# A change to a kernel

A Trainium2 kernel in raw Bass. Each change is traced through the code before it is run; then its result is given, and at the end why.

## The inputs

From the reference program:

~~~python
kernel_name = 'mk_decoder_preln_d2_seqx_r8_c7dfa6'
~~~

The reference program's inputs, by name, type and shape:

~~~text
x: float32 [32, 64, 128]
ctx_1024: float32 [32, 64, 128]
L0_attn_w_qkv: float32 [384, 128]
L0_attn_b_qkv: float32 [384]
L0_attn_ln_gamma: float32 [128]
L0_attn_ln_beta: float32 [128]
L0_xattn_w_q: float32 [128, 128]
L0_xattn_b_q: float32 [128]
L0_xattn_w_k: float32 [32, 128]
L0_xattn_b_k: float32 [32]
L0_xattn_w_v: float32 [32, 128]
L0_xattn_b_v: float32 [32]
L0_xattn_w_o: float32 [128, 128]
L0_xattn_b_o: float32 [128]
L0_ffn_gate_w: float32 [8, 128]
L0_ffn_lb_bias: float32 [8]
L0_ffn_expert_gate_w: float32 [8, 64, 128]
L0_ffn_expert_up_w: float32 [8, 64, 128]
L0_ffn_expert_down_w: float32 [8, 128, 64]
L0_ffn_shared_gate_w: float32 [128, 128]
L0_ffn_shared_up_w: float32 [128, 128]
L0_ffn_shared_down_w: float32 [128, 128]
L1_attn_Wkqv: float32 [16, 128, 264]
L1_attn_bkqv: float32 [16, 264]
L1_attn_Wp: float32 [128, 128]
L1_attn_bp: float32 [128]
L1_xattn_Wq: float32 [128, 128]
L1_xattn_bq: float32 [128]
L1_xattn_Wk: float32 [128, 128]
L1_xattn_bk: float32 [128]
L1_xattn_Wv: float32 [128, 128]
L1_xattn_bv: float32 [128]
L1_xattn_Wo: float32 [128, 128]
L1_xattn_bo: float32 [128]
L1_xattn_w1: float32 [64, 3]
L1_xattn_b1: float32 [64]
L1_xattn_w2: float32 [64, 64]
L1_xattn_b2: float32 [64]
L1_xattn_w3: float32 [1, 64]
L1_xattn_b3: float32 [1]
L1_ffn_w1: float32 [512, 128]
L1_ffn_conv_w: float32 [512, 1, 3]
L1_ffn_conv_b: float32 [512]
L1_ffn_w2: float32 [128, 512]
~~~

## The kernel

This version passes the check below. Parts that the changes do not touch are left out, as marked.

~~~python
from collections import namedtuple
from contextlib import ExitStack
import numpy as np
import concourse.bass as bass
from concourse import mybir
F32 = mybir.dt.float32
BF16 = mybir.dt.bfloat16
I32 = mybir.dt.int32
ALU = mybir.AluOpType
ACT = mybir.ActivationFunctionType
AX = mybir.AxisListType
B, S, D = 32, 64, 128
H, DH = 16, 8
P = 128
TILES = B * S // P
PAIRS = TILES // 2
TOK = 2 * P
PB = TOK // S
G = 4
HG = H // G
UNIT = 2 * HG * S
# ... lines 22 to 29 left out
PACKS = {
# ... lines 31 to 35 left out
    "D": [("D_wqT", H * D), ("D_wkT", H * D), ("D_wv", D), ("D_bq", H), ("D_bk", H), ("D_bv", D),
          ("D_wo", D), ("D_bo", D), ("D_causal", S)],
# ... lines 38 to 45 left out
    def __init__(self, sem, base=0):
        self.sem, self.base = sem, base
    def at(self, n):
        return self.base + (max(n, 0) if isinstance(n, int) else n)
def offsets():
    at, width = {}, {}
# ... lines 52 to 59 left out
def build(nc, x_in, ctx_in, packs_in, out):
    at, width = offsets()
    with ExitStack() as ctx:
        def sb(name, shape, dt=F32):
            return ctx.enter_context(nc.sbuf_tensor(name, shape, dt))
# ... lines 65 to 83 left out
        def w(name, rows=P):
            pack, o, n = at[name]
            return wt[pack][0:rows, o:o + n]
# ... lines 87 to 99 left out
        qT = sb("qT", [P, TOK])
# ... lines 101 to 120 left out
        big = sb("big", [P, TILES * H * S])
        kept = big[:].rearrange("p (t c) -> p t c", t=TILES)
        maps = big[:, FC * B * S:FC * B * S + H * D]
        hidden = big[:, 0:FC * B * S].rearrange("p (k n) -> p k n", k=FC)
        ksum = sb("ksum", [P, PB])
        bk64 = sb("bk64", [P, 1])
        ksb = sb("ksb", [P, PB, H])
        squares = sb("squares", [P, G, UNIT])
        esums = sb("esums", [P, 2, 2, H])
        feat = sb("feat", [P, 3, 2, H])
# ... lines 131 to 134 left out
        logt = sb("logt", [P, 2, H])
# ... lines 136 to 173 left out
        psT = [ctx.enter_context(nc.psum_tensor(f"psT{i}", [P, 512], F32)) for i in range(2)]
        psO = ctx.enter_context(nc.psum_tensor("psO", [P, 512], F32))
        psV = ctx.enter_context(nc.psum_tensor("psV", [P, 512], F32))
        tokensT = [xT, headsT]
        scorebank = [psS[0], psS[1], None]
        psK = ctx.enter_context(nc.psum_tensor("psK", [P, 512], F32))
        psQ = ctx.enter_context(nc.psum_tensor("psQ", [P, 512], F32))
        scorebank[2] = psQ
        hiddenbank = [psS[0], psS[1], psQ, psT[0], psT[1]]
        maskbank = [psS[0], psS[1], psT[0], psT[1]]
        downbank = [psV, psQ]
        psTb = [t[:, :].bitcast(BF16) for t in psT]
# ... lines 186 to 233 left out
        def pe_tokens_transposed(pe, a, j):
            n, s = a.n, a.s
            pe.wait_ge(n.normed.sem, n.normed.at(2 * j + 2))
            if a.wide:
                pe.wait_ge(s.q.sem, s.q.at(H * j))
            else:
                pe.wait_ge(s.k.sem, s.k.at(HG * j))
            if a is E1:
                pe.wait_ge(e.ksum.sem, e.ksum.at(j))
            for t in range(2):
                last = nc.tensor.transpose(psK[:, t * P:(t + 1) * P], xn[:, t, :], ident)
            last.then_inc(n.xT_ps.sem, 1)
        def pe_queries(pe, a, j):
            s = a.s
            pe.wait_ge(s.xT.sem, s.xT.at(j + 1))
            if a.wide:
                pe.wait_ge(s.pT.sem, s.pT.at(G * (j - 1)))
                pe.wait_ge(s.row.sem, s.row.at(j))
                for t in range(2):
                    o = psT[0][:, t * H:(t + 1) * H]
                    nc.tensor.matmul(o, xT[:, t * P:(t + 1) * P], rowq[:], start=True, stop=False)
                    last = nc.tensor.matmul(o, ones[:], biasprod[:], start=False, stop=True)
                last.then_inc(s.row_ps.sem, 1)
                return
            nc.tensor.matmul(psK[:, 0:TOK], w(a.w + "_wq"), xT[:], start=True, stop=True)
            if a.cross:
                pe.wait_ge(s.ctx.sem, s.ctx.at(16 * j + 16))
            nc.tensor.matmul(psK[:, TOK:2 * TOK], w(a.w + "_wk"), (cT if a.cross else xT)[:], start=True,
                             stop=True).then_inc(s.k_ps.sem, 1)
        def pe_front(pe, a, j):
            if a.queries:
                pe_tokens_transposed(pe, a, j)
                pe_queries(pe, a, j)
        def pe_value_projection(pe, a, j):
# ... lines 268 to 273 left out
            for b in range(PB):
                for e in range(2):
                    last = nc.tensor.matmul(psV[64 * e:64 * e + 64, b * 64:b * 64 + 64], (vT if a.cross else xT)[:, b * S:(b + 1) * S],
                                            w(a.w + "_wv")[:, 64 * e:64 * e + 64], start=True, stop=True)
            last.then_inc(s.v_ps.sem, 1)
        def act_tokens(act, a, j):
            n, s = a.n, a.s
            act.wait_ge(n.xT_ps.sem, n.xT_ps.at(j + 1))
            act.wait_ge(a.projected[0].sem, a.projected[0].at(a.projected[1] * j))
            if a.affine:
                nc.scalar.activation(xT[:], psK[:, 0:TOK], ACT.Identity, bias=w("beta"), scale=w("gamma")).then_inc(s.xT.sem, 1)
            else:
                nc.scalar.activation(xT[:], psK[:, 0:TOK], ACT.Copy).then_inc(s.xT.sem, 1)
        def act_queries(act, a, j, units=range(G)):
            s = a.s
            if isinstance(j, int) and j == 0:
                act.wait_ge(kb[a.st].sem, kb[a.st].at(2))
            act.wait_ge(s.k_ps.sem, s.k_ps.at(j + 1))
            for g in units:
# ... lines 293 to 301 stand in the diff
            act.wait_ge(s.scores.sem, s.scores.at(G * j))
            for h in range(HG):
                nc.scalar.activation(kx[:, h, :], psK[:, TOK:2 * TOK], ACT.Identity, bias=keybias[:, h:h + 1],
                                     scale=w("headmask")[:, h:h + 1]).then_inc(s.k.sem, 1)
        def dve_values(dve, a, j):
            s = a.s
            dve.wait_ge(s.v_ps.sem, s.v_ps.at(j + 1))
            dve.wait_ge(s.pv.sem, s.pv.at(G * j))
            v = psV[:, 0:PB * 64].rearrange("p (b q d) -> p b q d", b=PB, d=DH)
            bias = w(a.w + "_bv").rearrange("p (e q d) -> p e q d", e=2, d=DH)
            for e in range(2):
                r = slice(64 * e, 64 * e + 64)
                nc.vector.tensor_tensor(vbd[r, :, :, e, 0:DH], v[r, :, :, :], bc(bias[r, e, :, :], 1, PB),
                                        ALU.add).then_inc(s.v.sem, 1)
        def pe_scores(pe, a, j, units):
            s = a.s
            pe.wait_ge(s.q.sem, s.q.at(G * j + units[-1] + 1))
            pe.wait_ge(s.k.sem, s.k.at(HG * j + HG))
            pe.wait_ge(s.shift.sem, s.shift.at(G * j + max(units[-1] - 2, 0)))
            for g in units:
                for b in range(PB):
                    o = 64 * (b % 2)
                    last = nc.tensor.matmul(scorebank[g % 3][o:o + 64, (b // 2) * 256:(b // 2) * 256 + 256],
                                            qx[:, g, b * S:(b + 1) * S], kx[:, :, b * S:(b + 1) * S], start=True, stop=True)
                    if b == PB - 1:
                        last.then_inc(s.scores.sem, 1)
        def dve_rowmax(dve, a, j, g):
            s = a.s
            if a is E1 and g == 0:
                dve.wait_ge(e.kept.sem, e.kept.at(j))
            dve.wait_ge(s.scores.sem, s.scores.at(G * j + g + 1))
            nc.vector.tensor_reduce(rowmax[:, g, :, :].rearrange("p t h -> p (t h)"),
                                    scorebank[g % 3][:, :].rearrange("p (r m) -> p r m", m=S), AX.X, ALU.max).then_inc(s.rowmax.sem, 1)
        def dve_shift(dve, a, j, g):
            s = a.s
            dve.wait_ge(s.rowmax.sem, s.rowmax.at(G * j + g + 1))
            dve.wait_ge(s.exp.sem, s.exp.at(G * j + g - 3))
            if a is E1:
                dve.wait_ge(e_stored[g].sem, e_stored[g].at(16 * j))
            nc.vector.tensor_tensor(shifted[:, g, :].rearrange("p (r m) -> p r m", m=S),
                                    scorebank[g % 3][:, :].rearrange("p (r m) -> p r m", m=S),
                                    bc(rowmax[:, g, :, :].rearrange("p t h -> p (t h)"), 2, S), ALU.subtract).then_inc(s.shift.sem, 1)
        def act_exp(act, a, j, g):
            s = a.s
            act.wait_ge(s.shift.sem, s.shift.at(G * j + g + 1))
            if a is E2:
                nc.scalar.activation(tempered[:, g, :], tempered[:, g, :], ACT.Exp, scale=a.scale).then_inc(s.exp.sem, 1)
                return
            if a is E1:
                act.wait_ge(e.z.sem, e.z.at(G * j + g - 3))
                act.wait_ge(e.sq.sem, e.sq.at(G * j + g - 3))
            else:
                act.wait_ge(s.tr.sem, s.tr.at(G * j + g - 3))
            nc.scalar.activation(probs[:, g, :], shifted[:, g, :], ACT.Exp, scale=a.scale).then_inc(s.exp.sem, 1)
        def pe_transpose(pe, a, j, g):
            s = a.s
            pe.wait_ge(s.exp.sem, s.exp.at(G * j + g + 1))
            for k in range(4):
                last = nc.tensor.transpose(psT[a.tbank(g)][:, k * P:(k + 1) * P], a.p[:, g, k * P:(k + 1) * P], ident)
            last.then_inc(s.tr.sem, 1)
        def act_probsT(act, a, j, g):
            s = a.s
            act.wait_ge(s.tr.sem, s.tr.at(G * j + g + 1))
            nc.scalar.activation(probsT[:, g % 2, :, :].rearrange("p k n -> p (k n)"), psT[a.tbank(g)][:, :],
                                 ACT.Copy).then_inc(s.pT.sem, 1)
        def pe_values(pe, a, j, g):
            s = a.s
            if g == 0:
                pe.wait_ge(s.v.sem, s.v.at(2 * j + 2))
                pe.wait_ge(s.heads.sem, s.heads.at(j))
            pe.wait_ge(s.pT.sem, s.pT.at(G * j + g + 1))
            for t in range(2):
                for q in range(2):
                    hp = 2 * g + q
                    for b in range(2):
                        last = nc.tensor.matmul(O[64 * b:64 * b + 64, t, 2 * hp:2 * hp + 2, :],
                                                probsT[:, g % 2, 2 * t + q, 64 * b:64 * b + 64],
                                                vbd[:, 2 * t + b, hp, :, :], start=True, stop=True)
            last.then_inc(s.pv.sem, 1)
# ... lines 381 to 401 left out
        def pe_headsT(pe, a, j, more=True):
# ... lines 403 to 405 left out
            for t in range(2):
                last = nc.tensor.transpose(psV[:, TOK + t * P:TOK + (t + 1) * P], heads[:, t, :], ident)
            last.then_inc(s.headsT_ps.sem, 1)
        def pe_out(pe, a, j):
            s = a.s
            pe.wait_ge(s.headsT.sem, s.headsT.at(j + 1))
            for t in range(2):
                o = psV[:, TOK + t * D:TOK + (t + 1) * D]
                nc.tensor.matmul(o, headsT[:, t * P:(t + 1) * P], w(a.w + "_wo"), start=True, stop=False)
                last = nc.tensor.matmul(o, ones[0:1, 0:P], w(a.w + "_bo")[0:1, :], start=False, stop=True)
            last.then_inc(s.out_ps.sem, 1)
        def act_headsT(act, a, j):
# ... lines 418 to 420 left out
            nc.scalar.activation(headsT[:], psV[:, TOK:2 * TOK], ACT.Copy).then_inc(s.headsT.sem, 1)
        def dve_residual(dve, a, j):
            s = a.s
            if a.out_proj:
                dve.wait_ge(s.out_ps.sem, s.out_ps.at(j + 1))
                add = psV[:, TOK:2 * TOK].rearrange("p (t d) -> p t d", t=2)
# ... lines 427 to 430 left out
        slots = [psK[:, 0:TOK], psQ[:, 0:TOK], psT[1][:, 0:TOK]]
        def maps_dve(dve):
            nc.vector.tensor_tensor(biasprod[:], w("D_bq"), w("D_bk"), ALU.mult).then_inc(d.maps.sem, 1)
            dve.wait_ge(d.maps_ps.sem, d.maps_ps.at(1))
            nc.vector.tensor_copy(rowq[:], psV[:, 0:H]).then_inc(d.maps.sem, 1)
            nc.vector.tensor_copy(colq[:], psV[:, H:2 * H]).then_inc(d.maps.sem, 1)
        def maps_pe(pe):
            if "C" in STAGES:
                pe.wait_ge(c.res.sem, c.res.at(PAIRS))
            for h in range(H):
                col = slice(h * D, (h + 1) * D)
                nc.tensor.matmul(psV[:, h:h + 1], w("D_wqT")[:, col], w("D_bk")[:, h:h + 1], start=True, stop=True)
                last = nc.tensor.matmul(psV[:, H + h:H + h + 1], w("D_wkT")[:, col], w("D_bq")[:, h:h + 1], start=True, stop=True)
# ... lines 444 to 461 left out
        def pe_wide_scores(pe, a, j, g):
            s = a.s
            for h in range(HG * g, HG * g + HG):
# ... lines 465 to 469 left out
                for b in range(PB):
                    o, c = 64 * (b % 2), (b // 2) * 256 + (h % HG) * S
                    last = nc.tensor.matmul(psS[g % 2][o:o + 64, c:c + S], qh[:, h % 3, b * S:(b + 1) * S],
                                            xT[:, b * S:(b + 1) * S], start=True, stop=True)
                last.then_inc(s.scores.sem, 1)
        def act_wide_queries(act, a, j, heads_):
            s = a.s
            for h in heads_:
                act.wait_ge(s.q_ps.sem, s.q_ps.at(H * j + h + 1))
                act.wait_ge(s.scores.sem, s.scores.at(H * j + h - 2))
                nc.scalar.activation(qh[:, h % 3, :], slots[h % 3], ACT.Identity, bias=colq[:, h:h + 1]).then_inc(s.q.sem, 1)
        def act_rowterm(act, a, j):
# ... lines 482 to 484 left out
            nc.scalar.activation(rowterm[:].rearrange("p t h -> p (t h)"), psT[0][:, 0:2 * H], ACT.Copy).then_inc(s.row.sem, 1)
        def pool_cmask(pool, a, j):
            s = a.s
            pool.wait_ge(s.row.sem, s.row.at(j + 1))
            for g in range(G):
                pool.wait_ge(s.masked.sem, s.masked.at(G * j + g - 1))
                nc.gpsimd.tensor_tensor(cmask[:, g % 2, :].rearrange("p (t h m) -> p t h m", t=2, m=S),
                                        bc(bc(w("D_causal"), 1, HG), 1, 2),
                                        bc(rowterm[:, :, HG * g:HG * g + HG], 3, S), ALU.add).then_inc(s.cmask.sem, 1)
        def dve_wide_softmax(dve, a, j, g):
            s = a.s
            sh = shifted[:, g, :].rearrange("p (r m) -> p r m", m=S)
            mx = rowmax[:, g, :, :].rearrange("p t h -> p (t h)")
            dve.wait_ge(s.scores.sem, s.scores.at(H * j + HG * g + HG))
            dve.wait_ge(s.cmask.sem, s.cmask.at(G * j + g + 1))
            dve.wait_ge(s.exp.sem, s.exp.at(G * j + g - 3))
            nc.vector.tensor_tensor(shifted[:, g, :], psS[g % 2][:, :], cmask[:, g % 2, :], ALU.add).then_inc(s.masked.sem, 1)
            dve.wait_ge(s.masked.sem, s.masked.at(G * j + g + 1))
            nc.vector.tensor_reduce(mx, sh, AX.X, ALU.max).then_inc(s.rowmax.sem, 1)
            dve.wait_ge(s.rowmax.sem, s.rowmax.at(G * j + g + 1))
            nc.vector.tensor_tensor(sh, sh, bc(mx, 2, S), ALU.subtract).then_inc(s.shift.sem, 1)
# ... lines 506 to 511 stand in the diff
            nc.vector.scalar_tensor_tensor(out=ksb[:], in0=bc(ksum[:], 2, H), scalar=bk64[:], in1=bc(w("E_headblk"), 1, PB),
                                           op0=ALU.add, op1=ALU.mult).then_inc(e.ksb.sem, 1)
# ... lines 514 to 529 stand in the diff
            act.wait_ge(s.exp.sem, s.exp.at(G * j + g + 1))
            act.wait_ge(e.z2.sem, e.z2.at(G * j + g - 3))
            nc.scalar.activation(squares[:, g, :], probs[:, g, :], ACT.Square).then_inc(e.sq.sem, 1)
        def dve_sums(dve, a, j, g):
            s = a.s
            h4 = slice(HG * g, HG * g + HG)
            if g == 0:
                dve.wait_ge(e.var.sem, e.var.at(j))
            dve.wait_ge(s.exp.sem, s.exp.at(G * j + g + 1))
            nc.vector.tensor_reduce(esums[:, 0, :, h4], probs[:, g, :].rearrange("p (t h m) -> p t h m", t=2, m=S), AX.X,
                                    ALU.add).then_inc(e.z.sem, 1)
            dve.wait_ge(e.sq.sem, e.sq.at(G * j + g + 1))
            nc.vector.tensor_reduce(esums[:, 1, :, h4], squares[:, g, :].rearrange("p (t h m) -> p t h m", t=2, m=S), AX.X,
                                    ALU.add).then_inc(e.z2.sem, 1)
        def dve_keep(dve, a, j):
            dve.wait_ge(a.s.rowmax.sem, a.s.rowmax.at(G * j + G))
            dve.wait_ge(e.feat_ps.sem, e.feat_ps.at(j))
            nc.vector.tensor_scalar(feat[:, 1, :, :].rearrange("p t (g h) -> p t g h", h=HG),
                                    rowmax[:].rearrange("p g t h -> p t g h"), 1.0, None, ALU.mult).then_inc(e.kept.sem, 1)
        def dve_kept_softmax(dve, a, j, g):
            s = a.s
            dve.wait_ge(e_stored[g].sem, e_stored[g].at(16 * j + 16))
            dve.wait_ge(e.over_t.sem, e.over_t.at(j + 1))
            dve.wait_ge(s.tr.sem, s.tr.at(G * j + g - 3))
            nc.vector.tensor_tensor(tempered[:, g, :].rearrange("p (t h m) -> p t h m", t=2, m=S),
                                    kept[:, bass.ds(2 * j, 2), g * 256:(g + 1) * 256].rearrange("p t (h m) -> p t h m", m=S),
                                    bc(half_over_t[:, :, HG * g:HG * g + HG], 3, S), ALU.mult).then_inc(s.shift.sem, 1)
        def dve_variance(dve, j, step):
# ... lines 558 to 565 left out
            else:
                dve.wait_ge(e.v.sem, e.v.at(3 * j + 3))
                dve.wait_ge(e.feat_ps.sem, e.feat_ps.at(j))
                nc.vector.tensor_scalar(feat[:, 2, :, :], z2, 1.0 / S, 1.0 / (S - 1), ALU.subtract, ALU.mult).then_inc(e.var.sem, 1)
        def dve_features(dve, j):
            dve.wait_ge(e.feat_ps.sem, e.feat_ps.at(j + 1))
            dve.wait_ge(e.h_ps.sem, e.h_ps.at(2 * j))
            nc.vector.tensor_copy(feats[:], psT[1][0:3, 0:PB * H]).then_inc(e.feats.sem, 1)
        def dve_log_t(dve, j):
            dve.wait_ge(e.logt_ps.sem, e.logt_ps.at(j + 1))
            dve.wait_ge(e.inv_t.sem, e.inv_t.at(j))
            nc.vector.tensor_scalar(logt[:], psT[1][:, 0:2 * H].rearrange("p (t h) -> p t h", h=H), w("E_b3"),
                                    float(np.log(0.1)), ALU.add, ALU.max).then_inc(e.logt.sem, 1)
            dve.wait_ge(e.logt.sem, e.logt.at(j + 1))
            nc.vector.tensor_scalar(logt[:], logt[:], float(np.log(10.0)), None, ALU.min).then_inc(e.clipped.sem, 1)
        def dve_over_t(dve, j):
            dve.wait_ge(e.inv_t.sem, e.inv_t.at(j + 1))
            dve.wait_ge(E2.s.shift.sem, E2.s.shift.at(G * j))
            nc.vector.tensor_scalar(half_over_t[:], over_t[:], 0.5, None, ALU.mult).then_inc(e.over_t.sem, 1)
        def pe_features(pe, j):
# ... lines 586 to 591 stand in the diff
                                            feat[:, f, :, :].rearrange("p t h -> p (t h)"), start=(f == 0), stop=(f == 2))
            last.then_inc(e.feat_ps.sem, 1)
        def pe_network(pe, j, layer):
            if layer == 0:
                pe.wait_ge(e.feats.sem, e.feats.at(j + 1))
                nc.tensor.matmul(psT[1][:, 0:PB * H], w("E_w1", 3), feats[:], start=True, stop=True).then_inc(e.h_ps.sem, 1)
            elif layer == 1:
                pe.wait_ge(e.h.sem, e.h.at(2 * j + 1))
                nc.tensor.matmul(psT[1][:, 0:PB * H], w("E_w2"), hid1[:], start=True, stop=True).then_inc(e.h_ps.sem, 1)
            else:
                pe.wait_ge(e.h.sem, e.h.at(2 * j + 2))
                for b in range(2):
                    last = nc.tensor.matmul(psT[1][64 * b:64 * b + 64, 0:2 * H], w("E_w3"), hid2[:, b * 2 * H:(b + 1) * 2 * H],
                                            start=True, stop=True)
                last.then_inc(e.logt_ps.sem, 1)
        def act_network(act, j):
            act.wait_ge(e.h_ps.sem, e.h_ps.at(2 * j + 1))
            nc.scalar.activation(hid1[:], psT[1][:, 0:PB * H], ACT.Gelu, bias=w("E_b1")).then_inc(e.h.sem, 1)
            act.wait_ge(e.h_ps.sem, e.h_ps.at(2 * j + 2))
            act.wait_ge(e.logt_ps.sem, e.logt_ps.at(j))
            nc.scalar.activation(hid2[:], psT[1][:, 0:PB * H], ACT.Gelu, bias=w("E_b2")).then_inc(e.h.sem, 1)
        def act_inverse_t(act, j):
            act.wait_ge(e.clipped.sem, e.clipped.at(j + 1))
            act.wait_ge(e.over_t.sem, e.over_t.at(j))
            nc.scalar.activation(over_t[:], logt[:], ACT.Exp, scale=-1.0).then_inc(e.inv_t.sem, 1)
        def pe_hidden_tokens(pe, j):
            pe.wait_ge(cn.normed.sem, cn.normed.at(2 * j + 2))
            pe.wait_ge(c.xT.sem, c.xT.at(j))
            for t in range(2):
                last = nc.tensor.transpose(psK[:, t * P:(t + 1) * P], xn[:, t, :], ident)
# ... lines 622 to 635 left out
        def act_hidden_tokens(act, j, odd):
            act.wait_ge(cn.xT_ps.sem, cn.xT_ps.at(j + 1))
            act.wait_ge(c.gate_up.sem, c.gate_up.at(FC * (j - 1)))
            nc.scalar.activation(tokensT[odd][:], psK[:, 0:TOK], ACT.Copy).then_inc(c.xT.sem, 1)
# ... lines 640 to 698 left out
        def pe_choices(pe, j):
            pe.wait_ge(c.selp.sem, c.selp.at(j + 1))
            pe.wait_ge(c.selT.sem, c.selT.at(j))
            for t in range(2):
                last = nc.tensor.transpose(psK[0:E8, t * P:(t + 1) * P], selp[:, t, :], ident)
# ... lines 704 to 774 left out
        def pe_tokens(pe, j):
            pe.wait_ge(f.xq.sem, f.xq.at(2 * j + 2))
            pe.wait_ge(f.xs.sem, f.xs.at(3 * j))
            for t in range(2):
                last = nc.tensor.transpose(psK[:, t * P:(t + 1) * P], xi[:, t, :], ident)
            last.then_inc(fn.xT_ps.sem, 1)
        def act_shifts(act, j):
            act.wait_ge(fn.xT_ps.sem, fn.xT_ps.at(j + 1))
            act.wait_ge(f.h_ps.sem, f.h_ps.at(2 * j))
            src = psK[:, 0:TOK].rearrange("p (b m) -> p b m", m=S)
            for k in range(3):
                dst = xs[:, k, :].rearrange("p (b m) -> p b m", m=S)
                lo, hi = max(1 - k, 0), S - max(k - 1, 0)
# ... lines 788 to 820 left out
        def pe_second(pe, j, t):
# ... lines 822 to 828 left out
            for k in range(HC):
                last = nc.tensor.matmul(psV[:, t * D:(t + 1) * D], hT[:, t, k * P:(k + 1) * P], w2q[:, k * D:(k + 1) * D],
# ... lines 831 to 837 left out
        def dve_second_residual(dve, j, t):
# ... lines 839 to 842 left out
            nc.vector.scalar_tensor_tensor(out=tile, in0=psV[:, t * D:(t + 1) * D], scalar=outstep[:, t:t + 1], in1=tile,
                                           op0=ALU.mult, op1=ALU.add).then_inc(f.res.sem, 1)
        def dve_norm_stats(dve, a, j):
            n = a.n0 if a.affine else a.n
            norm_stats(dve, n, j, tile_of(x, j), a.n.rstd, j)
# ... lines 848 to 851 left out
        def dve_norm_apply(dve, a, j):
            norm_apply(dve, a.n, j, (lambda t: xm[:, t, :]) if a.affine else tile_of(x, j), xn, a.n.xT_ps, j)
        def dve_norm(dve, a, j):
            dve_norm_stats(dve, a, j)
            if a.affine:
                dve_norm_plain(dve, a, j)
            dve_norm_apply(dve, a, j)
# ... lines 859 to 872 left out
        def tempered_sync(sp):
            def step(i):
                if within(i, 0, PAIRS - 1):
                    sp.wait_ge(E1.s.k_ps.sem, E1.s.k_ps.at(i + 1))
                    sp.dma_start(cT[:], ctx_in[:, bass.ds((i + 1) * TOK, TOK)]).then_inc(E1.s.ctx.sem, 16)
                if within(i, 0, PAIRS):
                    sp.wait_ge(E2.s.v_ps.sem, E2.s.v_ps.at(i))
                    sp.dma_start(vT[:], ctx_in[:, bass.ds(i * TOK, TOK)]).then_inc(E2.s.vctx.sem, 16)
# ... lines 881 to 893 left out
        def over_bodies(eng, step, ahead=2):
# ... lines 895 to 897 left out
            for i in range(PAIRS - ahead, PAIRS):
                step(i, tokens=False, scores=i < PAIRS - 1)
        def attention_pe(pe, a):
            def step(i, before=True, tokens=True, scores=True):
                before = before and a.out_proj
                queries, tokens = scores and a.queries, tokens and a.queries
                if before:
                    pe_headsT(pe, a, i - 1)
                if queries:
                    pe_scores(pe, a, i + 1, (0,))
                pe_transpose(pe, a, i, 0)
                if before:
                    pe_out(pe, a, i - 1)
                if queries:
                    pe_scores(pe, a, i + 1, (1,))
                pe_transpose(pe, a, i, 1)
                if queries:
                    pe_scores(pe, a, i + 1, (2,))
                if scores:
                    pe_value_projection(pe, a, i + 1)
                if tokens:
                    pe_tokens_transposed(pe, a, i + 2)
                pe_values(pe, a, i, 0)
                if queries:
                    pe_scores(pe, a, i + 1, (3,))
                if tokens:
                    pe_queries(pe, a, i + 2)
                pe_transpose(pe, a, i, 2)
                pe_values(pe, a, i, 1)
                pe_transpose(pe, a, i, 3)
                pe_values(pe, a, i, 2)
                pe_values(pe, a, i, 3)
            def wide_step(i, before=True, tokens=True, scores=True):
# ... lines 931 to 934 left out
                for g in range(G):
                    pe_transpose(pe, a, i, g)
                    if before and g == 1:
                        pe_out(pe, a, i - 1)
# ... lines 939 to 944 left out
                    if tokens and g == 3:
                        pe_tokens_transposed(pe, a, i + 2)
                    pe_values(pe, a, i, g)
                if tokens:
                    pe_queries(pe, a, i + 2)
# ... lines 950 to 957 left out
            elif a.queries:
                pe_scores(pe, a, 0, (0, 1, 2))
                pe_scores(pe, a, 0, (3,))
# ... lines 961 to 963 left out
            if a.out_proj:
                pe_headsT(pe, a, PAIRS - 1, more=False)
                pe_out(pe, a, PAIRS - 1)
        def attention_act(act, a):
            def front(i):
                if a.queries:
                    act_tokens(act, a, i)
                    if a.wide:
                        act_rowterm(act, a, i)
                    else:
                        act_queries(act, a, i)
                        act_keys(act, a, i)
            def step(i, before=True, tokens=True, scores=True):
                tokens = tokens and a.queries
                if before and a.out_proj:
                    act_headsT(act, a, i - 1)
                act_probsT(act, a, i, 0)
                act_probsT(act, a, i, 1)
                if tokens:
                    act_tokens(act, a, i + 2)
                if scores:
                    act_exp(act, a, i + 1, 0)
                if tokens:
                    act_queries(act, a, i + 2, (0, 1))
                act_probsT(act, a, i, 2)
                act_probsT(act, a, i, 3)
                if tokens:
                    act_keys(act, a, i + 2)
                    act_queries(act, a, i + 2, (2, 3))
                if scores:
                    act_exp(act, a, i + 1, 1)
                    act_exp(act, a, i + 1, 2)
                    act_exp(act, a, i + 1, 3)
            def wide_step(i, before=True, tokens=True, scores=True):
                for g in range(G):
                    if scores:
                        act_wide_queries(act, a, i + 1, range(HG * g, HG * g + 2))
                    act_probsT(act, a, i, g)
                    if before and g == 1:
                        act_headsT(act, a, i - 1)
                    if scores:
                        act_wide_queries(act, a, i + 1, range(HG * g + 2, HG * g + 3))
                        if g:
                            act_exp(act, a, i + 1, g - 1)
                        act_wide_queries(act, a, i + 1, range(HG * g + 3, HG * g + HG))
                if tokens:
                    front(i + 2)
                if scores:
                    act_exp(act, a, i + 1, 3)
# ... lines 1013 to 1017 left out
            for g in range(G):
                if g == 3:
                    front(1)
                act_exp(act, a, 0, g)
# ... lines 1022 to 1024 left out
        def bias_copies(dve, a):
            nc.vector.tensor_scalar(querybias[:], w("groupmask"), w(a.w + "_bq"), None, ALU.mult).then_inc(kb[a.st].sem, 1)
            nc.vector.tensor_scalar(keybias[:], w("headmask"), w(a.w + "_bk"), None, ALU.mult).then_inc(kb[a.st].sem, 1)
        def attention_dve(dve, a):
            def softmax(i, after_first, after_second, residual):
# ... lines 1030 to 1036 left out
                elif a.queries:
# ... lines 1038 to 1040 left out
                    dve_shift(dve, a, i, 0)
                    after_first()
                    dve_rowmax(dve, a, i, 2)
                    dve_shift(dve, a, i, 1)
                    dve_rowmax(dve, a, i, 3)
                    dve_shift(dve, a, i, 2)
                    after_second()
                    dve_shift(dve, a, i, 3)
                else:
                    dve_kept_softmax(dve, a, i, 0)
                    after_first()
                    dve_kept_softmax(dve, a, i, 1)
                    dve_kept_softmax(dve, a, i, 2)
                    dve_kept_softmax(dve, a, i, 3)
            def step(i, before=True, tokens=True, scores=True):
                tokens = tokens and a.queries
# ... lines 1057 to 1059 left out
                def after_first():
                    if tokens and a.affine:
                        dve_norm_plain(dve, a, i + 3)
                    elif tokens and a.wide:
                        dve_norm_apply(dve, a, i + 2)
                    if not a.queries:
                        residual(i - 1)
                def after_second():
                    if tokens and not a.wide:
                        dve_norm_apply(dve, a, i + 3)
                    if a.wide:
                        residual(i - 1)
                if tokens:
                    dve_norm_stats(dve, a, i + (2 if a.wide else 3))
# ... lines 1074 to 1106 left out
            if a.wide:
                pool.wait_ge(loads["D"].sem, loads["D"].at(16))
                pool_norm(pool, a, 0)
                pool_norm(pool, a, 1)
                over_pairs(pool, wide_step, PAIRS - 2)
                pool_cmask(pool, a, PAIRS - 2)
                pool_cmask(pool, a, PAIRS - 1)
            else:
                over_pairs(pool, step, PAIRS)
        def within(i, lo, hi):
            return lo <= i < hi if isinstance(i, int) else True
        def over_tempered(eng, step, last=PAIRS - 2):
            for i in range(3):
                step(i)
            with eng.Fori(3, last) as i:
                step(i)
            for i in range(last, PAIRS + 3):
                step(i)
# ... lines 1125 to 1168 stand in the diff
            over_tempered(pe, step)
        def tempered_act(act):
            def step(i):
                first, mlp, second, output = within(i, 0, PAIRS), within(i, 1, PAIRS + 1), within(i, 2, PAIRS + 2), within(i, 3, PAIRS + 3)
                tokens = within(i, 0, PAIRS - 1)
                def unit(g):
                    if first:
                        act_exp(act, E1, i, g)
                        act_squares(act, E1, i, g)
# ... lines 1178 to 1260 stand in the diff
            dve_keysum(dve, E1, 0)
            over_tempered(dve, step)
            dve.wait_ge(E2.s.res.sem, E2.s.res.at(PAIRS))
        def over_twos(eng, step):
            step(0, 0)
            step(1, 1)
            with eng.Fori(1, PAIRS // 2 - 1) as i:
                step(2 * i, 0)
                step(2 * i + 1, 1)
            step(PAIRS - 2, 0)
            step(PAIRS - 1, 1, more=False)
        def experts_pe(pe):
            def hidden_step(j, odd, more=True):
                pe_router(pe, j, odd)
                pe_hidden(pe, j, odd, (0, 1))
                if more:
                    pe_hidden_tokens(pe, j + 1)
                pe_hidden(pe, j, odd, (2, 3, 4))
# ... lines 1279 to 1291 left out
        def experts_act(act):
# ... lines 1293 to 1297 left out
            def choices_copy(j):
                act.wait_ge(c.sel_ps.sem, c.sel_ps.at(j + 1))
                act.wait_ge(c.mask_ps.sem, c.mask_ps.at(4 * j))
                nc.scalar.activation(selT[:], psK[0:E8, 0:TOK], ACT.Copy).then_inc(c.selT.sem, 1)
# ... lines 1302 to 1306 left out
        def experts_dve(dve):
            def hidden_step(j, norm=True):
                dve_logits(dve, j)
                dve_hidden(dve, j, (0, 1, 2))
                if norm:
# ... lines 1312 to 1322 left out
            hidden_step(PAIRS - 2, norm=False)
            hidden_step(PAIRS - 1, norm=False)
# ... lines 1325 to 1372 left out
        def convolved_dve(dve):
# ... lines 1374 to 1377 left out
            def step(i, norm=True):
                dve_bias(dve, i + 1, 0)
                dve_second_residual(dve, i, 0)
                if norm:
# ... lines 1382 to 1394 left out
            step(PAIRS - 3, norm=False)
            step(PAIRS - 2, norm=False)
# ... lines 1397 to 1403 left out
        E1 = attention("E1", wst="E", cross=True, values=False, out_proj=False)
        E2 = attention("E2", wst="E", cross=True, queries=False, scale=1.0, guard=True)
        e = sems("E", "q bk64 ksum ksb mean_ps mean sq z z2 kept var feat_ps feats h_ps h logt_ps logt clipped inv_t over_t v "
# ... lines 1407 to 1410 left out
        mapbank = [psS[0], psS[1], psT[0], psT[1]]
# ... lines 1412 to 1462 left out
        def _(dve):
            dve.wait_ge(load.x.sem, load.x.at(16))
            dve.wait_ge(init.pool.sem, init.pool.at(6))
            for p in STAGES:
# ... lines 1467 to 1475 left out
                elif p == "E":
                    nc.vector.tensor_scalar(bk64[:], w("E_bk"), float(S), None, ALU.mult).then_inc(e.bk64.sem, 1)
# ... lines 1478 to 1499 left out
def layouts(i):
# ... lines 1501 to 1546 left out
    c.update({
# ... lines 1548 to 1551 left out
        "D_causal": np.where(np.arange(S)[None, :] <= (r % S)[:, None], 0.0, -1e30).astype(f),
    })
    featsel = np.zeros((P, 2, 3, 3), f)
    for b in range(2):
        for n, v in enumerate((1 / S / DH ** 0.5, 1 / S / DH ** 0.5, 1 / S)):
# ... lines 1557 to 1568 left out
def kernel(**inputs):
# ... lines 1570 to 1574 left out
    arrays = {
        "x_tiles": np.ascontiguousarray(i["x"].reshape(TILES, P, D).transpose(1, 0, 2).reshape(P, TILES * D)),
        "ctx_T": np.ascontiguousarray(i["ctx_1024"].reshape(B * S, D).T),
# ... lines 1578 to 1586 left out
    return got.reshape(P, TILES, D).transpose(1, 0, 2).reshape(B, S, D)
~~~

## The check

Each version is built for the chip and then run in the instruction-level simulator with its race detector on. The run must end, and the outputs must be finite and agree with the reference within bounds. A version can fail by a data race, a semaphore race, a deadlock, NaN or inf, wrong values, a read of memory that it has not written, or a refusal by the build. The simulator fills memory that was never written with NaN and refuses most reads of bytes that still belong to an earlier tile.

## Change 1, to the kernel above

~~~diff
--- before.py
+++ after.py
@@ -293,9 +293,9 @@
                 act.wait_ge(s.scores.sem, s.scores.at(G * j + g - 3))
                 nc.scalar.activation(qx[:, g, :], psK[:, 0:TOK], ACT.Identity, bias=querybias[:, g:g + 1],
                                      scale=w("groupmask")[:, g:g + 1]).then_inc(s.q.sem, 1)
-            if a is E1:
-                act.wait_ge(e.mean_ps.sem, e.mean_ps.at(j))
-                nc.scalar.activation(qT[:], psK[:, 0:TOK], ACT.Identity, bias=w(a.w + "_bq")).then_inc(e.q.sem, 1)
+        def act_plain_queries(act, a, j):
+            act.wait_ge(e.mean_ps.sem, e.mean_ps.at(j))
+            nc.scalar.activation(qT[:], psK[:, 0:TOK], ACT.Identity, bias=w(a.w + "_bq")).then_inc(e.q.sem, 1)
         def act_keys(act, a, j):
             s = a.s
             act.wait_ge(s.k_ps.sem, s.k_ps.at(j + 1))
@@ -506,6 +506,7 @@
         def dve_keysum(dve, a, j):
             s = a.s
             dve.wait_ge(s.k.sem, s.k.at(HG * j + HG))
+            dve.wait_ge(e.q.sem, e.q.at(j + 1))
             nc.vector.tensor_reduce(ksum[:], psK[:, TOK:2 * TOK].rearrange("p (b m) -> p b m", m=S), AX.X, ALU.add).then_inc(e.ksum.sem, 1)
             dve.wait_ge(e.ksum.sem, e.ksum.at(j + 1))
             dve.wait_ge(e.mean_ps.sem, e.mean_ps.at(j))
@@ -514,16 +515,16 @@
         def pe_means(pe, a, j):
             pe.wait_ge(e.ksb.sem, e.ksb.at(j + 1))
             pe.wait_ge(e.q.sem, e.q.at(j + 1))
-            pe.wait_ge(e.logt.sem, e.logt.at(j))
+            pe.wait_ge(E2.s.v.sem, E2.s.v.at(2 * (j - 1)))
             for b in range(PB):
                 o = 64 * (b % 2)
-                last = nc.tensor.matmul(psT[1][o:o + 64, (b // 2) * H:(b // 2 + 1) * H], qT[:, b * S:(b + 1) * S], ksb[:, b, :],
+                last = nc.tensor.matmul(psV[o:o + 64, (b // 2) * H:(b // 2 + 1) * H], qT[:, b * S:(b + 1) * S], ksb[:, b, :],
                                         start=True, stop=True)
             last.then_inc(e.mean_ps.sem, 1)
         def dve_means(dve, a, j):
             dve.wait_ge(e.mean_ps.sem, e.mean_ps.at(j + 1))
             dve.wait_ge(e.feat_ps.sem, e.feat_ps.at(j))
-            nc.vector.tensor_scalar(feat[:, 0, :, :], psT[1][:, 0:2 * H].rearrange("p (t h) -> p t h", h=H),
+            nc.vector.tensor_scalar(feat[:, 0, :, :], psV[:, 0:2 * H].rearrange("p (t h) -> p t h", h=H),
                                     1.0 / S, None, ALU.mult).then_inc(e.mean.sem, 1)
         def act_squares(act, a, j, g):
             s = a.s
@@ -586,6 +587,7 @@
             pe.wait_ge(e.var.sem, e.var.at(j + 1))
             pe.wait_ge(e.kept.sem, e.kept.at(j + 1))
             pe.wait_ge(e.mean.sem, e.mean.at(j + 1))
+            pe.wait_ge(e.logt.sem, e.logt.at(j))
             for b in range(2):
                 for f in range(3):
                     last = nc.tensor.matmul(psT[1][0:3, b * 2 * H:(b + 1) * 2 * H], w("E_featsel")[:, 9 * b + 3 * f:9 * b + 3 * f + 3],
@@ -1125,44 +1127,48 @@
         def tempered_pe(pe):
             def step(i):
                 first, mlp, second, output = within(i, 0, PAIRS), within(i, 1, PAIRS + 1), within(i, 2, PAIRS + 2), within(i, 3, PAIRS + 3)
+                tokens = within(i, 0, PAIRS - 1)
                 if first:
                     pe_scores(pe, E1, i, (0,))
+                if tokens:
+                    pe_tokens_transposed(pe, E1, i + 1)
                 if output:
                     pe_headsT(pe, E2, i - 3, more=within(i, 3, PAIRS + 2))
-                if mlp:
-                    pe_features(pe, i - 1)
                 if first:
                     pe_scores(pe, E1, i, (1,))
-                if output:
-                    pe_out(pe, E2, i - 3)
-                if second:
-                    pe_transpose(pe, E2, i - 2, 0)
+                if tokens:
+                    pe_queries(pe, E1, i + 1)
                 if first:
                     pe_scores(pe, E1, i, (2,))
                 if mlp:
+                    pe_features(pe, i - 1)
+                if output:
+                    pe_out(pe, E2, i - 3)
+                if first:
+                    pe_means(pe, E1, i)
+                if second:
+                    pe_transpose(pe, E2, i - 2, 0)
+                if mlp:
+                    if first:
+                        pe.wait_ge(e.mean.sem, e.mean.at(i + 1))
                     pe_value_projection(pe, E2, i - 1)
-                    pe_network(pe, i - 1, 0)
+                if first:
+                    pe_scores(pe, E1, i, (3,))
                 if second:
                     pe_values(pe, E2, i - 2, 0)
                     pe_transpose(pe, E2, i - 2, 1)
-                if first:
-                    pe_scores(pe, E1, i, (3,))
-                if within(i, 0, PAIRS - 1):
-                    pe_tokens_transposed(pe, E1, i + 1)
+                if mlp:
+                    pe_network(pe, i - 1, 0)
+                if second:
+                    pe_values(pe, E2, i - 2, 1)
+                    pe_transpose(pe, E2, i - 2, 2)
                 if mlp:
                     pe_network(pe, i - 1, 1)
                 if second:
-                    pe_values(pe, E2, i - 2, 1)
-                    pe_transpose(pe, E2, i - 2, 2)
-                if within(i, 0, PAIRS - 1):
-                    pe_queries(pe, E1, i + 1)
+                    pe_values(pe, E2, i - 2, 2)
+                    pe_transpose(pe, E2, i - 2, 3)
                 if mlp:
                     pe_network(pe, i - 1, 2)
-                if second:
-                    pe_values(pe, E2, i - 2, 2)
-                    pe_transpose(pe, E2, i - 2, 3)
-                if first:
-                    pe_means(pe, E1, i)
                 if second:
                     pe_values(pe, E2, i - 2, 3)
             pe_front(pe, E1, 0)
@@ -1178,83 +1184,103 @@
                 if second:
                     act_exp(act, E2, i - 2, 0)
                     act_exp(act, E2, i - 2, 1)
+                if tokens:
+                    act_tokens(act, E1, i + 1)
                 if output:
                     act_headsT(act, E2, i - 3)
+                if tokens:
+                    act_queries(act, E1, i + 1, (0, 1))
                 if second:
                     act_probsT(act, E2, i - 2, 0)
-                    act_exp(act, E2, i - 2, 2)
-                    act_exp(act, E2, i - 2, 3)
-                    act_probsT(act, E2, i - 2, 1)
                 unit(0)
                 if tokens:
-                    act_tokens(act, E1, i + 1)
+                    act_queries(act, E1, i + 1, (2,))
+                    act_keys(act, E1, i + 1)
+                    act_queries(act, E1, i + 1, (3,))
+                    act_plain_queries(act, E1, i + 1)
+                if second:
+                    act_exp(act, E2, i - 2, 2)
+                    act_probsT(act, E2, i - 2, 1)
+                unit(1)
+                if second:
+                    act_exp(act, E2, i - 2, 3)
                 if mlp:
                     act_network(act, i - 1)
                 if second:
                     act_probsT(act, E2, i - 2, 2)
-                if tokens:
-                    act_queries(act, E1, i + 1)
-                    act_keys(act, E1, i + 1)
-                if mlp:
-                    act_inverse_t(act, i - 1)
-                unit(1)
                 unit(2)
                 if second:
                     act_probsT(act, E2, i - 2, 3)
                 unit(3)
+                if mlp:
+                    act_inverse_t(act, i - 1)
             act_tokens(act, E1, 0)
             act_queries(act, E1, 0)
+            act_plain_queries(act, E1, 0)
             act_keys(act, E1, 0)
             over_tempered(act, step)
         def tempered_dve(dve):
             def step(i):
                 first, mlp, second, output = within(i, 0, PAIRS), within(i, 1, PAIRS + 1), within(i, 2, PAIRS + 2), within(i, 3, PAIRS + 3)
                 norm = within(i, 0, PAIRS - 2)
-                for k in range(4):
+                def temper(g):
                     if second:
-                        dve_kept_softmax(dve, E2, i - 2, k)
+                        dve_kept_softmax(dve, E2, i - 2, g)
+                def variance(k):
                     if mlp:
                         dve_variance(dve, i - 1, k)
-                if norm:
-                    dve_norm_stats(dve, E1, i + 2)
+                temper(0)
+                variance(0)
+                temper(1)
+                variance(1)
                 if first:
                     dve_rowmax(dve, E1, i, 0)
+                variance(2)
+                if first:
                     dve_rowmax(dve, E1, i, 1)
+                variance(3)
+                if first:
+                    dve_shift(dve, E1, i, 0)
                 if output:
                     dve_residual(dve, E2, i - 3)
                 if first:
-                    dve_shift(dve, E1, i, 0)
-                if mlp:
-                    dve_features(dve, i - 1)
+                    dve_means(dve, E1, i)
+                temper(2)
                 if first:
                     dve_rowmax(dve, E1, i, 2)
                     dve_shift(dve, E1, i, 1)
-                if norm:
-                    dve_norm_apply(dve, E1, i + 2)
+                temper(3)
                 if first:
                     dve_sums(dve, E1, i, 0)
                     dve_rowmax(dve, E1, i, 3)
                     dve_shift(dve, E1, i, 2)
+                if mlp:
+                    dve_features(dve, i - 1)
+                if first:
                     dve_shift(dve, E1, i, 3)
+                if norm:
+                    dve_norm_stats(dve, E1, i + 2)
+                if first:
+                    dve_sums(dve, E1, i, 1)
+                if norm:
+                    dve_norm_apply(dve, E1, i + 2)
+                if first:
+                    dve_sums(dve, E1, i, 2)
                 if mlp:
                     dve_log_t(dve, i - 1)
-                    dve_over_t(dve, i - 1)
                 if first:
-                    dve_sums(dve, E1, i, 1)
-                    dve_means(dve, E1, i)
-                if within(i, 0, PAIRS - 1):
-                    dve_keysum(dve, E1, i + 1)
-                if first:
-                    dve_sums(dve, E1, i, 2)
+                    dve_sums(dve, E1, i, 3)
+                    dve_keep(dve, E1, i)
                 if second:
                     dve_reciprocal(dve, E2, i - 2)
                 if mlp:
                     dve_values(dve, E2, i - 1)
                 if second:
                     dve_heads(dve, E2, i - 2)
-                if first:
-                    dve_sums(dve, E1, i, 3)
-                    dve_keep(dve, E1, i)
+                if mlp:
+                    dve_over_t(dve, i - 1)
+                if within(i, 0, PAIRS - 1):
+                    dve_keysum(dve, E1, i + 1)
             bias_copies(dve, E1)
             dve_norm(dve, E1, 0)
             dve_norm(dve, E1, 1)
~~~

### Trace

1. The diff, in order.
 - `act_queries`: the `qT` activation (reads psK 0:256, counts `e.q`) becomes `act_plain_queries`.
 - `dve_keysum`: gains a wait on `e.q` at j+1 before reading psK 256:512.
 - `pe_means`: the output moves from psT[1] 0:32 to psV 0:32; the wait on `e.logt` at j is replaced by `E2.s.v` at 2*(j-1).
 - `dve_means`: reads psV 0:32.
 - `pe_features`: gains `e.logt` at j.
 - `tempered_pe`: reordered; a wait on `e.mean` at i+1 precedes `pe_value_projection` when `first` holds.
 - `tempered_act`, `tempered_dve`: reordered; `act_plain_queries` is called in the prologue and in the step.

2. Sizes. TILES = 32*64/128 = 16, PAIRS = 8, TOK = 256, PB = 4. psV is one [128, 512] fp32 bank. Its users in this stage are the value projection (0:256), `dve_values` (0:256), headsT and out (256:512), `act_headsT` and `dve_residual` (256:512), and now the means (0:32).

3. `qT` and psK. In the prologue ACT runs queries, plain queries, then keys; in the step it runs keys, query 3, then plain. Can PE overwrite psK before plain reads it? `pe_tokens_transposed` for j waits `e.ksum.at(j)`, that is, `dve_keysum(j-1)`, which now waits `e.q.at(j)`. That wait also keeps DVE's psK read apart from ACT's plain read of the same bank. Overwriting `qT` is covered by `act.wait_ge(e.mean_ps.sem, e.mean_ps.at(j))`: pair 1 needs mean_ps 1, given by `pe_means(0)` earlier in PE step 0. Ordered.

4. The removed `e.logt` wait in means. psT[1] is next written by `pe_features(j)`, which now waits logt j. At step i, j = i-1, so logt must be i-1, supplied by `dve_log_t(i-2)` in step i-1. The features matmul also waits mean j+1. psT[1] no longer holds the means, and `dve_features` precedes network 0 through `e.feats`. No hazard is left there.

5. psV 0:32 against values. `pe_means(i)` waits v at 2*(i-1): projections 0 to i-2 consumed, two increments each. At i=0 the bound clamps to 0, at i=1 it is 0, at i=3 it is 4. Step i-1 projected i-2, so the count is exact. The next projection waits mean i+1, after `dve_means(i)` has read. The overlapping bytes are protected both ways.

6. Deadlock, step 0. PE scores 0, tokens(1) (k 4, ksum 1 from prologue keysum), scores 1, then queries(1), which needs xT 2 from `act_tokens(1)`; ACT reaches that first. `act_queries` units 0 and 1 for j=1 need scores 1 and 2, issued already. Scores 2 follow; means(0) needs ksb 1 and q 1. Scores 3 needs shift 1. `act_keys(1)` needs scores 4, and no PE instruction before scores 3 needs those keys.

7. Deadlock, middle step i=3. PE features(2) needs var and kept from earlier DVE work. Means(3) needs ksb 4 from the end of DVE step 2. Transpose(1,0) needs E2's first exp, at the head of ACT. DVE residual(0) needs out_ps 1, issued before means; `dve_means(3)` follows it. Network 0 needs feats, which comes after `dve_sums` 0 and rowmax 3; between them these depend on scores 4 and ACT unit 0, earlier on PE and ACT. Values 1 needs probsT 1, after temper 2 and its exp. ACT's two network layers meet PE network 0 and 1 in order. `act_inverse_t` at ACT's end needs `dve_log_t`, whose predecessor sums 2 needs ACT unit 2, earlier. `dve_over_t` comes after it. No cycle among printed lines; waits in lines 268-273 and 403-405 are unseen.

8. Last steps: i=8 has no `first`, so neither the means nor the mean wait is issued; i=10 has only `output`. Counts stay consistent.

9. psV as a bank. Is every pair of accesses by two engines ordered? `act_headsT` against `pe_out`: `pe_out` waits headsT j+1, so ACT has finished. `dve_residual(i-3)` against the PE instruction after `pe_out(i-3)` is the remaining pair. PE now issues:
 `pe_out(pe, E2, i - 3)` then `pe_means(pe, E1, i)`.
 The first ends with `last.then_inc(s.out_ps.sem, 1)`; DVE then waits out_ps at j+1 and reads `add = psV[:, TOK:2 * TOK]`.

10. Which waits stand in `pe_means(3)`? ksb 4: from `dve_keysum(3)`, the last thing of DVE step 2. q 4: ACT step 2. v 4: `dve_values(1)`, DVE step 2. All are events of step 2. `dve_residual(E2, 0)` is in DVE step 3, after four temper and variance pieces, two rowmaxes and shift 0. None of the three waits implies it, and `E2.s.res` is not named in `pe_means`, printed whole.

11. Thus at i=3, once `pe_out(0)` completes, PE writes psV partitions 0-127 columns 0:32 with four matmuls while DVE may be reading psV columns 256:512 of the same partitions. The bytes are disjoint. The Trainium skill's page on PSUM states that a TensorE write and a VectorE access in one bank and quadrant collide even at disjoint columns, and that ordering must be by bank, not address. The means cover both 64-row halves, hence all four quadrants.

12. Does a later line close it? The `e.mean.at(i+1)` wait before the value projection orders the residual before the projection, since DVE produces mean after the residual. But it stands behind `pe_means` on PE, and so cannot hold the means. In the old order the means went to psT[1], and the next psV writer after `pe_out` was the value projection, whose waits are unseen. The pair is new here and recurs for i = 3 to 7.

13. Accumulation state: `start=True` on the means clears bits in psV, but each out group has closed with `stop=True` before it, and the means do not accumulate. Values are otherwise unaffected.

14. Weighing. No printed cycle, unwritten read or illegal operand appears. The fault expected first is the unordered PE write of psV by `pe_means(3)` beside DVE's residual read of psV in step 3: a PSUM bank conflict, reported as a data race. The doubt left is whether the detector treats disjoint columns of one bank as a conflict; the check counts bank conflicts among the accesses that must be ordered.

Verdict before the run: it fails with a data race (chance of passing: 14 in 100).

### Result

The version failed with a data race.

~~~text
PsumBankConflict: PSUM bank conflict (core 0): DVE READ(psV) and the earlier PE WRITE(psV) both use PSUM bank 5, partitions 0-31, and nothing orders them: the earlier instruction is PE instruction #2928 and engine DVE is only synchronized with PE instructions through #2925.
Prior Instruction I-7516 :  PE Matmult out=[dt.float32@psV_set+16:[[512, 64], [1, 16]]] in=[dt.float32@ksb_set+32:[[64, 128], [1, 16]], dt.float32@qT_set+128:[[256, 128], [1, 64]]] start_tensor_calc=True stop_tensor_calc=True tile_size=(128, 64) tile_position=(0, 0) 
Current Instruction I-3912 : DVE TensorTensor out=[dt.float32@x_set:R[DVE_tmp_3921][[2048, 128], [1, 256]]] in=[dt.float32@psV_set+256:[[512, 128], [1, 256]], dt.float32@x_set:R[DVE_tmp_3921][[2048, 128], [1, 256]]] op=AluOpType.add  update:S[res]++1
~~~

## Trying a fix

Steps 10 and 11 found it. PE #2928 is the b=2 matmul of `pe_means` (psV+16, qT+128, ksb+32); the DVE read is `dve_residual` at psV+256, bank 5, synchronized only through #2925. The means must wait for `E2.s.res` of pair j-3, count j-2.

~~~diff
--- before.py
+++ after.py
@@ -517,4 +517,5 @@
             pe.wait_ge(e.q.sem, e.q.at(j + 1))
             pe.wait_ge(E2.s.v.sem, E2.s.v.at(2 * (j - 1)))
+            pe.wait_ge(E2.s.res.sem, E2.s.res.at(j - 2))
             for b in range(PB):
                 o = 64 * (b % 2)
~~~

In step 3, residual 0 raises `res` to 1, which is j-2, before the means write psV; earlier pairs clamp to 0. `pe_out` already stands before the means, and DVE needs only scores 0 and 1 and earlier work to reach the residual, so no cycle appears. The last steps have no means. What remains is a second conflict hidden so far, or a wait in a left-out line that closes a cycle. Chance of passing: 87 in 100.

The patched version passed the check.

The run confirms that waiting for `E2.s.res` at j-2 closes the pair, with no deadlock; the patched version was not run on a chip. It cures the fault and keeps the change, but gives up the overlap of the means with the residual. The wait could also stand in `tempered_pe` before `pe_means`. The forecast's "scores 0 and 1 and earlier work" covers the way to the residual; `dve_residual` itself also waits for `out_ps`, so for `pe_out` and `act_headsT` of the same step, and `pe_out` stands before the means.

## Why change 1 failed

The Trainium skill's page on PSUM decides it: guard by bank and quadrant, not by address. Before the change the means went to psT[1], so PE's next write of psV after `pe_out` was the value projection, whose waits stand in left-out lines.

On a chip an overlap raises `PSUM_COLLISION` and gives wrong read data, by that page; not run.

The trace in hindsight. The trace's forecast was right, and steps 10 and 11 decided it. Step 10 is false where it puts the residual "after four temper and variance pieces": two temper and four variance calls stand before it, six in all, with the two rowmaxes and shift 0 as stated. The conclusion is unaffected. The doubt in step 14, whether disjoint columns count, is settled: they do. Steps 7 and 12 noted their unseen waits in lines 268-273 or 403-405; the patched version's run shows no fault there.

To carry over. When a matmul output moves into a PSUM bank that other stages use, list every read and write of that bank by another engine in the quadrants that the matmul writes, disjoint columns included, and find the wait that orders each one against the new write.
